# A change to a kernel

A Trainium2 kernel in Tile for eight cores. Each change is traced through the code before it is run; then its result is given, and at the end why.

## The inputs

From the reference program:

~~~python
kernel_name = 'mk_vit_tower_d1_tok_img4096_r4_60071d'
~~~

The reference program's inputs, by name, type and shape, before any split over the cores:

~~~text
x: bfloat16 [16, 128, 64, 2]
L0_tok_log_dt: bfloat16 [128]
L0_tok_B: bfloat16 [128, 64, 2]
L0_tok_inv_A_real: bfloat16 [128, 64]
L0_tok_A_imag: bfloat16 [128, 64]
L0_attn_wq: bfloat16 [4096, 1024]
L0_attn_wk: bfloat16 [1024, 1024]
L0_attn_wv: bfloat16 [1024, 1024]
L0_attn_wo: bfloat16 [1024, 4096]
L0_ffn_W: bfloat16 [1024, 1024]
L0_ffn_bias: bfloat16 [1024]
L0_ffn_A: bfloat16 [16, 16, 1024]
L0_ffn_Bf: bfloat16 [16, 1024, 16]
L0_ffn_coeffs: bfloat16 [16]
L0_ffn_scales: bfloat16 [16]
~~~

## The kernel

This version passes the check below. Parts that the changes do not touch are left out, as marked.

~~~python
# ... lines 1 to 4 stand in the diff
BF = mybir.dt.bfloat16
ACT = mybir.ActivationFunctionType
ALU = mybir.AluOpType
AX = mybir.AxisListType
R8 = ("core_a", "core_b", "hbm")
GROUPS = [list(range(8))]
MAGIC = 12582912.0
def input_shard_spec():
    return {
        "x": (None, R8, None, None),
        "L0_tok_log_dt": (R8,),
        "L0_tok_B": (R8, None, None),
        "L0_tok_inv_A_real": (R8, None),
        "L0_tok_A_imag": (R8, None),
        "L0_attn_wq": (R8, None),
        "L0_attn_wk": (R8, None),
        "L0_attn_wv": (R8, None),
        "L0_attn_wo": (R8, None),
        "L0_ffn_W": (R8, None),
        "L0_ffn_Bf": (None, R8, None),
    }
def _consts():
    import ml_dtypes
    p = np.arange(128)
    half = (p >= 64).astype(np.float64)
    inv = 1.0 / 10000.0 ** (np.arange(0, 128, 2, dtype=np.float64) / 128)
    ang = np.arange(128)[None, :] * inv[p % 64][:, None]
    cos = np.cos(ang)
    sin = np.sin(ang) * np.where(p < 64, -1.0, 1.0)[:, None]
    mask = np.where(np.arange(128)[None, :] <= p[:, None], 0.0, -1e30)
    f = np.zeros((128, 128 + 128 + 128 + 128 + 16 + 8), np.float32)
    f[:, 0:128] = np.arange(128)[None, :]
    f[:, 128:256] = cos
    f[:, 256:384] = sin
    f[:, 384:512] = mask
    f[:, 512:520] = 128.0 * np.arange(8)[None, :]
    f[:, 520:528] = 128.0 * np.arange(8)[None, :]
    k = 528
    f[:, k + 0] = np.where(half, 0.5, 0.25)
    f[:, k + 1] = np.where(half, 0.0, 0.25)
    f[:, k + 2] = np.where(half, 0.75, 0.0)
    f[:, k + 3] = np.where(half, 0.0, -1.0)
    f[:, k + 4] = np.where(half, 1.0, 0.0)
    f[:, k + 5] = 1e-5
    f[:, k + 6] = 0.25
    f[:, k + 7] = 1.0
    b = np.zeros((128, 256), np.float32)
    b[:, 0:128] = np.eye(128)
    b[:, 128:256] = 1.0 / 1024
# ... lines 54 to 59 stand in the diff
    cf_d = nc.inline_tensor(cf_np, name="cst_f")
    cb_d = nc.inline_tensor(cb_np, name="cst_b")
    with tc.sbuf_pool(name="const", bufs=1) as cp, tc.sbuf_pool(
        name="work", bufs=2
    ) as wp, tc.sbuf_pool(name="nat", bufs=3) as np_, tc.psum_pool(name="mm", bufs=4) as pmm, tc.psum_pool(
        name="sc", bufs=2
    ) as psc, tc.psum_pool(name="tr", bufs=2) as ptr:
        cf = cp.tile([128, 536], F32, name="cf")
        cb = cp.tile([128, 256], BF, name="cb")
        ident = cb[:, 0:128]
        ones = cb[:, 128:256]
        iota = cf[:, 0:128]
        K = 528
        wv_all = cp.tile([128, 8, 8, 128], BF, name="wv_all")
        wk_all = cp.tile([128, 8, 8, 128], BF, name="wk_all")
        wq_all = [cp.tile([128, 8, 8, 128], BF, name=f"wq_all{j}") for j in range(4)]
        wo_all = [cp.tile([128, 8, 8, 128], BF, name=f"wo_all{j}") for j in range(2)]
        xT = cp.tile([128, 8, 2, 8, 16], BF, name="xT")
        shared = [wv_all, wk_all, *wq_all, *wo_all, xT]
        prm_b = cp.tile([16, 320], BF, name="prm_b")
        ld_b = cp.tile([128, 16], BF, name="ld_b")
        xn = cp.tile([128, 2, 128], BF, name="xn")
        nc.sync.dma_start(out=cf[:], in_=cf_d[:, :])
        nc.scalar.dma_start(out=cb[:], in_=cb_d[:, :])
        nc.scalar.dma_start(out=ld_b[:], in_=ins["L0_tok_log_dt"][:].partition_broadcast(128))
        nc.sync.dma_start(out=prm_b[:, 0:64], in_=ins["L0_tok_inv_A_real"][:, :])
        nc.sync.dma_start(out=prm_b[:, 64:128], in_=ins["L0_tok_A_imag"][:, :])
        nc.sync.dma_start(out=prm_b[:, 128:256], in_=ins["L0_tok_B"][:, :, :].rearrange("h n r -> h (n r)"))
        nc.scalar.dma_start(
            out=xn[:],
            in_=ins["x"][:, :, :, :].rearrange("(t c) h n r -> (c h) t (n r)", t=2)
            if False
            else ins["x"][:, :, :, :].rearrange("c h n r -> (c h) (n r)").rearrange("(t p) f -> p t f", p=128),
        )
        nat = {}
        def load_nat(name, ap):
            t = np_.tile([128, 1024], BF, name="nat")
            nc.sync.dma_start(out=t[:], in_=ap)
            nat[name] = t
        bias_b = cp.tile([128, 1024], BF, name="bias_b")
        early = tc.sbuf_pool(name="early", bufs=1)
        ep = early.__enter__()
        dt = cp.tile([128, 16], F32, name="dt")
        S.activation(dt[:], ld_b[:], ACT.Exp)
        pt = psc.tile([128, 512], F32, name="sc")
        prm = ep.tile([128, 4, 16], F32, name="prm")
        srcs = [
            prm_b[:, 0:64],
            prm_b[:, 64:128],
            prm_b[:, 128:256].rearrange("h (n r) -> h n r", r=2)[:, :, 0],
            prm_b[:, 128:256].rearrange("h (n r) -> h n r", r=2)[:, :, 1],
        ]
        dup = ep.tile([16, 4, 2, 64], BF, name="dup")
        for i, s in enumerate(srcs):
            V.tensor_copy(dup[:, i, :, :], s.unsqueeze(1).to_broadcast([16, 2, 64]))
        for i in range(4):
            T.matmul(
                pt[:, i * 16 : (i + 1) * 16],
                lhsT=dup[:, i, :, :].rearrange("h a n -> h (a n)"),
                rhs=ident[0:16, 0:16],
                start=True,
                stop=True,
            )
        V.tensor_copy(prm[:].rearrange("p a h -> p (a h)"), pt[:, 0:64])
        ai, Br, Bi = prm[:, 1, :], prm[:, 2, :], prm[:, 3, :]
        sm = ep.tile([128, 24, 16], F32, name="sm")
        def s_(i):
            return sm[:, i, :]
        ar, dar, f0, E, t0, t1, rden = (s_(i) for i in range(7))
        S.activation(ar, prm[:, 0, :], ACT.Exp)
        V.tensor_scalar(ar, ar, -1.0, None, op0=ALU.mult)
        V.tensor_tensor(dar, ar, dt[:], op=ALU.mult)
        V.tensor_tensor(t0, ai, dt[:], op=ALU.mult)
        V.tensor_scalar(t0, t0, 1.0 / (2 * math.pi), None, op0=ALU.mult)
        V.tensor_scalar(t1, t0, MAGIC, MAGIC, op0=ALU.add, op1=ALU.subtract)
        V.tensor_tensor(f0, t0, t1, op=ALU.subtract)
        ph = ep.tile([128, 16, 128], F32, name="ph")
        pu = ep.tile([128, 16, 128], F32, name="pu")
        V.tensor_tensor(
            ph[:],
            f0.unsqueeze(2).to_broadcast([128, 16, 128]),
            iota.unsqueeze(1).to_broadcast([128, 16, 128]),
            op=ALU.mult,
        )
        V.tensor_scalar(pu[:], ph[:], cf[:, K : K + 1], MAGIC, op0=ALU.add, op1=ALU.add)
        V.scalar_tensor_tensor(
# ... lines 146 to 149 left out
            op0=ALU.subtract,
            op1=ALU.subtract,
# ... lines 152 to 154 left out
        V.tensor_tensor(
            pa[:, :, 0:16],
            f0.unsqueeze(2).to_broadcast([128, 16, 16]),
            cf[:, 512:528].unsqueeze(1).to_broadcast([128, 16, 16]),
            op=ALU.mult,
        )
        V.tensor_scalar(pa[:, :, 0:8], pa[:, :, 0:8], 0.25, None, op0=ALU.add)
        V.tensor_scalar(pa[:, :, 16], f0, cf[:, K + 1 : K + 2], None, op0=ALU.add)
        V.tensor_scalar(pa[:, :, 17], f0, cf[:, K + 2 : K + 3], None, op0=ALU.add)
        V.tensor_scalar(pau[:], pa[:], MAGIC, MAGIC, op0=ALU.add, op1=ALU.subtract)
        V.tensor_tensor(pa[:], pa[:], pau[:], op=ALU.subtract)
        mb = ep.tile([128, 16, 128], BF, name="mb")
        for h in range(16):
            S.activation(mb[:, h, :], iota, ACT.Exp, scale=dar[:, h : h + 1])
        ma = ep.tile([128, 16, 8], F32, name="ma")
        V.tensor_tensor(
            ma[:],
            dar.unsqueeze(2).to_broadcast([128, 16, 8]),
            cf[:, 512:520].unsqueeze(1).to_broadcast([128, 16, 8]),
            op=ALU.mult,
        )
        S.activation(ma[:], ma[:], ACT.Exp)
        S.activation(E, dar, ACT.Exp)
        vb = ep.tile([128, 16, 128], BF, name="vb")
        ph2pi = s_(20)[:, 0:1]
        V.tensor_scalar(ph2pi, cf[:, K : K + 1], 2 * math.pi, None, op0=ALU.mult)
        S.activation(pa[:], pa[:], ACT.Sin, scale=2 * math.pi)
        S.activation(vb[:], ph[:], ACT.Sin, scale=-2 * math.pi, bias=ph2pi)
        V.tensor_tensor(vb[:], vb[:], mb[:], op=ALU.mult)
        X1, X2, U1, U2, G1, G2 = (s_(i) for i in range(7, 13))
        V.tensor_tensor(X1, E, pa[:, :, 16], op=ALU.mult)
        V.tensor_scalar(X1, X1, cf[:, K + 3 : K + 4], None, op0=ALU.add)
        V.tensor_tensor(X2, E, pa[:, :, 17], op=ALU.mult)
        V.tensor_scalar(X2, X2, cf[:, K + 4 : K + 5], None, op0=ALU.add)
        V.tensor_tensor(t0, ar, ar, op=ALU.mult)
        V.tensor_tensor(t1, ai, ai, op=ALU.mult)
        V.tensor_tensor(t0, t0, t1, op=ALU.add)
        V.reciprocal(rden, t0)
        V.tensor_scalar(rden, rden, 2.0, None, op0=ALU.mult)
        def lin(o, a, p, b, q, op):
            V.tensor_tensor(t0, a, p, op=ALU.mult)
            V.tensor_tensor(t1, b, q, op=ALU.mult)
            V.tensor_tensor(o, t0, t1, op=op)
        lin(U1, X1, ar, X2, ai, ALU.add)
        lin(U2, X1, ai, X2, ar, ALU.subtract)
        V.tensor_tensor(U1, U1, rden, op=ALU.mult)
        V.tensor_tensor(U2, U2, rden, op=ALU.mult)
        lin(G1, Br, U1, Bi, U2, ALU.add)
        lin(G2, Br, U2, Bi, U1, ALU.subtract)
        W1 = cp.tile([128, 16, 8], BF, name="W1")
        W2 = cp.tile([128, 16, 8], BF, name="W2")
        wa = ep.tile([128, 4, 16, 8], F32, name="wa")
        ca, sa = pa[:, :, 0:8], pa[:, :, 8:16]
        g1b = G1.unsqueeze(2).to_broadcast([128, 16, 8])
        g2b = G2.unsqueeze(2).to_broadcast([128, 16, 8])
        V.tensor_tensor(wa[:, 0], g1b, ca, op=ALU.mult)
        V.tensor_tensor(wa[:, 1], g2b, sa, op=ALU.mult)
        V.tensor_tensor(wa[:, 2], g2b, ca, op=ALU.mult)
        V.tensor_tensor(wa[:, 3], g1b, sa, op=ALU.mult)
        V.tensor_tensor(wa[:, 0], wa[:, 0], wa[:, 1], op=ALU.add)
        V.tensor_tensor(wa[:, 2], wa[:, 2], wa[:, 3], op=ALU.subtract)
        V.tensor_tensor(W1[:], wa[:, 0], ma[:], op=ALU.mult)
        V.tensor_tensor(W2[:], wa[:, 2], ma[:], op=ALU.mult)
        xri = ep.tile([128, 2, 16, 16], BF, name="xri")
        xd = ep.tile([128, 2, 2, 2, 64], BF, name="xd")
        for t in range(2):
            for r in range(2):
                V.tensor_copy(
                    xd[:, t, r, :, :],
                    xn[:, t, :].rearrange("p (n r) -> p n r", r=2)[:, :, r].unsqueeze(1).to_broadcast([128, 2, 64]),
                )
        px = psc.tile([128, 512], F32, name="sc")
        for t in range(2):
            for r in range(2):
                T.matmul(
                    px[:, (r * 2 + t) * 128 : (r * 2 + t + 1) * 128],
                    lhsT=xd[:, t, r, :, :].rearrange("p a n -> p (a n)"),
                    rhs=ident,
                    start=True,
                    stop=True,
                )
        S.activation(
            xri[:].rearrange("p r h c -> p r c h"),
            px[:].rearrange("p (r c h) -> p r c h", r=2, c=16),
            ACT.Copy,
        )
        P12 = ep.tile([128, 2, 16, 8, 16], BF, name="P12", tag="pu")
        P1, P2 = P12[:, 0], P12[:, 1]
        for P, r, W in ((P1, 0, W1), (P2, 1, W2)):
            for a in range(2):
                hs = slice(a * 8, a * 8 + 8)
                V.tensor_tensor(
                    P[:, hs],
                    xri[:, r, hs].unsqueeze(2).to_broadcast([128, 8, 8, 16]),
                    W[:, hs].unsqueeze(3).to_broadcast([128, 8, 8, 16]),
                    op=ALU.mult,
                )
        for a in range(2):
            hs = slice(a * 8, a * 8 + 8)
            V.tensor_tensor(P1[:, hs], P1[:, hs], P2[:, hs], op=ALU.add)
        xs = ep.tile([128, 16, 8, 16], BF, name="xs")
        for q in range(4):
            pk = pmm.tile([128, 512], F32, name="mm")
            for i in range(4):
                h = q * 4 + i
                T.matmul(
                    pk[:, i * 128 : (i + 1) * 128],
                    lhsT=vb[:, h, :],
                    rhs=P1[:, h].rearrange("p a c -> p (a c)"),
                    start=True,
                    stop=True,
                )
            o = xs[:, :, :, q * 4 : q * 4 + 4]
            i_ = pk[:].rearrange("p (h a c) -> p c a h", h=4, a=8)
            if q % 2:
                V.tensor_copy(o, i_)
            else:
                S.activation(o, i_, ACT.Copy)
        def prep(name, centre, alt):
            w = nat[name]
            dst = np_.tile([128, 1024], BF, name="snd")
            if centre:
                nm = wp.tile([128, 1], F32, name="nmean")
                V.tensor_reduce(nm[:], w[:], axis=AX.X, op=ALU.add)
                V.tensor_scalar(nm[:], nm[:], -1.0 / 1024, None, op0=ALU.mult)
                V.tensor_scalar(w[:], w[:], nm[:], None, op0=ALU.add)
            p = ptr.tile([128, 1024], BF, name="tr")
            for a in range(8):
                T.transpose(p[:, a * 128 : (a + 1) * 128], w[:, a * 128 : (a + 1) * 128], ident)
            if alt:
                V.tensor_copy(dst[:], p[:])
# ... lines 286 to 352 stand in the diff
        V.tensor_tensor(mean[:], mean[:], mean[:], op=ALU.mult)
# ... lines 354 to 359 stand in the diff
            T.matmul(
                prt[:, c : c + 1],
                lhsT=rstd[0:1, c * 128 : (c + 1) * 128],
                rhs=cf[0:1, K + 7 : K + 8],
                start=True,
# ... lines 365 to 589 stand in the diff
~~~

## The check

Each version is built for the chip and then run in the instruction-level simulator with its race detector on. The run must end, and the outputs must be finite and agree with the reference within bounds. A version can fail by a data race, a semaphore race, a deadlock, NaN or inf, wrong values, a read of memory that it has not written, or a refusal by the build. The simulator fills memory that was never written with NaN and refuses most reads of bytes that still belong to an earlier tile. Tile gives a tile its slot at its first write; tiles of one tag take their slots in the order in which the code first writes them, while other ready work may be reordered; a deadlock over slots is found when the kernel is built.

## Change 1, to the kernel above

~~~diff
--- before.py
+++ after.py
@@ -1,4 +1,5 @@
 import math
+from contextlib import ExitStack
 import numpy as np
 from concourse import mybir
 F32 = mybir.dt.float32
@@ -54,6 +55,7 @@
     return f, b.astype(ml_dtypes.bfloat16)
 def kernel(tc, ins, outs):
     nc = tc.nc
+    ctx = ExitStack()
     V, S, G, T = nc.vector, nc.scalar, nc.gpsimd, nc.tensor
     out = outs[0]
     cf_np, cb_np = _consts()
@@ -286,67 +288,95 @@
             else:
                 S.activation(dst[:], p[:], ACT.Copy)
             return dst
-        sems = []
         def ag(cc, k, dst, src):
             inc = cc.remote_dma_broadcast_einops(
                 dst[:].rearrange("p r a o -> p r (a o)"), src[:], remote_sem=cc.sems[k], repeat="R p f -> S p R f"
             )
-            sems.append((cc.sems[k], inc, dst))
+            cc.wait_inc(cc.sems[k], inc, acquire=[dst[:]])
         with tc.collective(replica_groups=GROUPS, shared_outs=[t[:] for t in shared], sems=9) as cc:
+            load_nat("wk", ins["L0_attn_wk"][:, :])
             load_nat("wv", ins["L0_attn_wv"][:, :])
-            load_nat("wk", ins["L0_attn_wk"][:, :])
-            ag(cc, 0, wv_all, prep("wv", True, 0))
+            ag(cc, 0, wk_all, prep("wk", True, 1))
             inc = cc.remote_dma_broadcast_einops(
                 xT[:].rearrange("p r c a h -> p r (c a h)"),
                 xs[:].rearrange("p (s c) a h -> p s (c a h)", s=8),
                 remote_sem=cc.sems[1],
                 rearrange="R p s f -> s p R f",
             )
-            sems.append((cc.sems[1], inc, xT))
-            ag(cc, 2, wk_all, prep("wk", True, 1))
+            cc.wait_inc(cc.sems[1], inc, acquire=[xT[:]])
+            ag(cc, 2, wv_all, prep("wv", True, 0))
             for j in range(4):
                 load_nat(f"wq{j}", ins["L0_attn_wq"][j * 128 : (j + 1) * 128, :])
                 ag(cc, 3 + j, wq_all[j], prep(f"wq{j}", True, j % 2))
             for j in range(2):
                 load_nat(f"wo{j}", ins["L0_attn_wo"][:, j * 1024 : (j + 1) * 1024])
                 ag(cc, 7 + j, wo_all[j], prep(f"wo{j}", False, j % 2))
-            for sem, inc, dst in sems:
-                cc.wait_inc(sem, inc, acquire=[dst[:]])
         early.__exit__(None, None, None)
         late = tc.sbuf_pool(name="late", bufs=1)
         lp = late.__enter__()
-        latew = tc.sbuf_pool(name="latew", bufs=2)
-        lw = latew.__enter__()
+        lw = ctx.enter_context(tc.sbuf_pool(name="latew", bufs=2))
+        l3 = ctx.enter_context(tc.sbuf_pool(name="late3", bufs=3))
+        l4 = ctx.enter_context(tc.sbuf_pool(name="late4", bufs=4))
+        ET = mybir.EngineType
+        ctx.enter_context(tc.manual_schedule(engines={ET.PE, ET.Activation, ET.DVE, ET.Pool}))
+        A_n = lp.tile([128, 2, 1024], BF, name="A_n")
+        nc.sync.dma_start(out=A_n[:], in_=ins["L0_ffn_A"][:, :, :].rearrange("(t e) r d -> (e r) t d", t=2))
+        Bf_n = lp.tile([128, 16, 16], BF, name="Bf_n")
+        nc.sync.dma_start(out=Bf_n[:], in_=ins["L0_ffn_Bf"][:, :, :].rearrange("e o r -> o e r"))
+        wer = lp.tile([128, 4], BF, name="wer")
+        for t in range(2):
+            for i, nm in enumerate(("L0_ffn_coeffs", "L0_ffn_scales")):
+                nc.sync.dma_start(
+                    out=wer[:, 2 * i + t : 2 * i + t + 1],
+                    in_=ins[nm][8 * t : 8 * t + 8].unsqueeze(1).to_broadcast([8, 16]).unsqueeze(2),
+                )
+        nc.sync.dma_start(out=bias_b[:], in_=ins["L0_ffn_bias"][:].partition_broadcast(128))
+        for nm, ap in (
+            ("wo2", ins["L0_attn_wo"][:, 2048:3072]),
+            ("wo3", ins["L0_attn_wo"][:, 3072:4096]),
+            ("ww", ins["L0_ffn_W"][:, :]),
+        ):
+            load_nat(nm, ap)
         xc = cp.tile([128, 8, 2, 8, 16], BF, name="xc")
-        for c in range(2):
-            V.tensor_copy(xc[:, :, c], xT[:, :, c].rearrange("p r a h -> p a r h"))
-        xsq = lp.tile([128, 8, 256], BF, name="xsq", tag="hN")
         xcf = xc[:].rearrange("p a c r h -> p a (c r h)")
+        xsq = lp.tile([128, 8, 256], BF, name="xsq")
+        V.tensor_copy(xc[:, :, 0], xT[:, :, 0].rearrange("p r a h -> p a r h"))
+        S.activation(xc[:, :, 1], xT[:, :, 1].rearrange("p r a h -> p a r h"), ACT.Copy)
         V.tensor_tensor(xsq[:], xcf, xcf, op=ALU.mult)
-        pst = psc.tile([128, 512], F32, name="sc")
-        def xtok(t, a, c=None):
-            if t is xsq:
-                return t[:, a, :]
-            if c is None:
-                return xcf[:, a, :]
-            return xcf[:, a, c * 128 : (c + 1) * 128]
-        Vt = cp.tile([128, 2, 1024], BF, name="Vt")
-        pvs = []
-        for c in range(2):
-            for q in range(2):
-                p = pmm.tile([128, 512], F32, name="mm")
+        cosr = cp.tile([128, 2, 128], F32, name="cosr")
+        sinr = cp.tile([128, 2, 128], BF, name="sinr")
+        cos2 = cosr[:].rearrange("p c s -> p (c s)").unsqueeze(1).to_broadcast([128, 2, 256])
+        sin2 = sinr[:].rearrange("p c s -> p (c s)").unsqueeze(1).to_broadcast([128, 2, 256])
+        def two(ap):
+            return ap.rearrange("p (k t) -> p k t", k=2)
+        def project(w, g0, direct=False):
+            p = pmm.tile([128, 512], F32, name="mm")
+            for i in range(2):
                 for a in range(8):
                     T.matmul(
-                        p[:],
-                        lhsT=xtok(xc, a, c),
-                        rhs=wv_all[:, q * 4 : q * 4 + 4, a, :],
+                        p[:, i * 256 : (i + 1) * 256],
+                        lhsT=w[:, g0 + i, a, :],
+                        rhs=xT[:, :, :, a, :].rearrange("p r c h -> p c r h") if direct else xcf[:, a, :],
                         start=a == 0,
                         stop=a == 7,
                     )
-                pvs.append((c, q, p))
-        for i, src in enumerate((xc, xsq)):
+            return p
+        def rope(dst, p):
+            qs = lw.tile([128, 512], BF, name="qs")
+            S.activation(qs[0:64, :], p[64:128, :], ACT.Copy)
+            S.activation(qs[64:128, :], p[0:64, :], ACT.Copy)
+            m1 = lw.tile([128, 512], BF, name="m1")
+            V.tensor_tensor(two(m1[:]), two(p[:]), cos2, op=ALU.mult)
+            V.tensor_tensor(two(qs[:]), two(qs[:]), sin2, op=ALU.mult)
+            G.tensor_tensor(dst, qs[:], m1[:], op=ALU.add)
+        Kt = cp.tile([128, 8, 256], BF, name="Kt")
+        def kdst(g):
+            return Kt[:, g : g + 2, :].rearrange("p g t -> p (g t)")
+        pk = [project(wk_all, 0, True), project(wk_all, 2, True)]
+        pst = psc.tile([128, 512], F32, name="sc")
+        for i, src in enumerate((xcf, xsq)):
             for a in range(8):
-                T.matmul(pst[:, i * 256 : (i + 1) * 256], lhsT=ones, rhs=xtok(src, a), start=a == 0, stop=a == 7)
+                T.matmul(pst[:, i * 256 : (i + 1) * 256], lhsT=ones, rhs=src[:, a, :], start=a == 0, stop=a == 7)
         rstd = cp.tile([128, 256], F32, name="rstd")
         mean = cp.tile([128, 256], F32, name="mean")
         V.tensor_copy(mean[:], pst[:, 0:256])
@@ -354,6 +384,15 @@
         V.tensor_tensor(rstd[:], pst[:, 256:512], mean[:], op=ALU.subtract)
         S.activation(rstd[:], rstd[:], ACT.Ln, bias=cf[:, K + 5 : K + 6])
         S.activation(rstd[:], rstd[:], ACT.Exp, scale=-0.5)
+        V.tensor_tensor(
+            cosr[:], rstd[:].rearrange("p (c s) -> p c s", c=2),
+            cf[:, 128:256].unsqueeze(1).to_broadcast([128, 2, 128]), op=ALU.mult,
+        )
+        V.tensor_tensor(
+            sinr[:], rstd[:].rearrange("p (c s) -> p c s", c=2),
+            cf[:, 256:384].unsqueeze(1).to_broadcast([128, 2, 128]), op=ALU.mult,
+        )
+        pk += [project(wk_all, 4), project(wk_all, 6)]
         rT = cp.tile([128, 2], F32, name="rT")
         prt = psc.tile([128, 512], F32, name="sc")
         for c in range(2):
@@ -365,225 +404,269 @@
                 stop=True,
             )
         V.tensor_copy(rT[:], prt[:, 0:2])
-        cosr = cp.tile([128, 2, 128], F32, name="cosr")
-        sinr = cp.tile([128, 2, 128], BF, name="sinr")
-        V.tensor_tensor(
-            cosr[:], rstd[:].rearrange("p (c s) -> p c s", c=2),
-            cf[:, 128:256].unsqueeze(1).to_broadcast([128, 2, 128]), op=ALU.mult,
-        )
-        V.tensor_tensor(
-            sinr[:], rstd[:].rearrange("p (c s) -> p c s", c=2),
-            cf[:, 256:384].unsqueeze(1).to_broadcast([128, 2, 128]), op=ALU.mult,
-        )
-        for c, q, p in pvs:
-            S.activation(Vt[:, c, q * 512 : (q + 1) * 512], p[:], ACT.Copy, scale=rT[:, c : c + 1])
-        def rope(dst, p):
-            qs = lw.tile([128, 512], BF, name="qs")
-            S.activation(qs[0:64, :], p[64:128, :], ACT.Copy)
-            S.activation(qs[64:128, :], p[0:64, :], ACT.Copy)
-            m1 = lw.tile([128, 512], BF, name="m1")
-            V.tensor_tensor(
-                m1[:].rearrange("p (k t) -> p k t", k=2),
-                p[:].rearrange("p (k t) -> p k t", k=2),
-                cosr[:].rearrange("p c s -> p (c s)").unsqueeze(1).to_broadcast([128, 2, 256]),
-                op=ALU.mult,
-            )
-            V.tensor_tensor(
-                qs[:].rearrange("p (k t) -> p k t", k=2),
-                qs[:].rearrange("p (k t) -> p k t", k=2),
-                sinr[:].rearrange("p c s -> p (c s)").unsqueeze(1).to_broadcast([128, 2, 256]),
-                op=ALU.mult,
-            )
-            V.tensor_tensor(dst, qs[:], m1[:], op=ALU.add)
-        def project(dst, w, g0):
-            p = pmm.tile([128, 512], F32, name="mm")
-            for i in range(2):
+        for i in range(4):
+            rope(kdst(2 * i), pk[i])
+        Vt = cp.tile([128, 2, 1024], BF, name="Vt")
+        for c in range(2):
+            for q in range(2):
+                p = pmm.tile([128, 512], F32, name="mm")
                 for a in range(8):
                     T.matmul(
-                        p[:, i * 256 : (i + 1) * 256],
-                        lhsT=w[:, g0 + i, a, :],
-                        rhs=xtok(xc, a),
+                        p[:],
+                        lhsT=xcf[:, a, c * 128 : (c + 1) * 128],
+                        rhs=wv_all[:, q * 4 : q * 4 + 4, a, :],
                         start=a == 0,
                         stop=a == 7,
                     )
-            rope(dst, p)
-        Kt = cp.tile([128, 8, 256], BF, name="Kt")
-        for g in range(0, 8, 2):
-            project(Kt[:, g : g + 2, :].rearrange("p g t -> p (g t)"), wk_all, g)
+                S.activation(Vt[:, c, q * 512 : (q + 1) * 512], p[:], ACT.Copy, scale=rT[:, c : c + 1])
         attnT = lp.tile([128, 8, 4, 256], BF, name="attnT")
         scl = 1.0 / math.sqrt(128.0)
-        def attend(j, g0, c, Q):
+        units = [(j, g) for j in range(4) for g in (0, 2, 4, 6)]
+        N = len(units)
+        pq, Qs, PR, SU, PT, PO = {}, {}, {}, {}, {}, {}
+        def proj(u):
+            j, g = units[u]
+            pq[u] = project(wq_all[j], g)
+        def ropeq(u):
+            Qs[u] = l4.tile([128, 512], BF, name="Q")
+            rope(Qs[u][:], pq.pop(u))
+        def blk(i, c):
+            return slice(i * 256 + c * 128, i * 256 + c * 128 + 128)
+        IC = [(i, c) for i in range(2) for c in range(2)]
+        def scores(u):
+            j, g = units[u]
             ps = psc.tile([128, 512], F32, name="sc")
-            for i in range(4):
+            Q = Qs.pop(u)
+            for i, c in IC:
                 T.matmul(
-                    ps[:, i * 128 : (i + 1) * 128],
-                    lhsT=Q[:, i, c * 128 : (c + 1) * 128],
-                    rhs=Kt[:, g0 + i, c * 128 : (c + 1) * 128],
+                    ps[:, blk(i, c)],
+                    lhsT=Q[:, blk(i, c)],
+                    rhs=Kt[:, g + i, c * 128 : (c + 1) * 128],
                     start=True,
                     stop=True,
                 )
-            s = lw.tile([128, 4, 128], F32, name="s")
-            V.tensor_tensor(
-                s[:],
-                ps[:].rearrange("p (i k) -> p i k", i=4),
-                cf[:, 384:512].unsqueeze(1).to_broadcast([128, 4, 128]),
-                op=ALU.add,
-            )
-            mx = wp.tile([128, 4], F32, name="mx")
-            V.tensor_reduce(mx[:], s[:], axis=AX.X, op=ALU.max)
-            V.tensor_scalar(mx[:], mx[:], -scl, None, op0=ALU.mult)
-            pr = lw.tile([128, 4, 128], BF, name="pr")
-            sums = wp.tile([128, 4], F32, name="sums")
-            for i in range(4):
+            return ps
+        def softmax(u, ps):
+            s = lw.tile([128, 512], F32, name="s")
+            mx = l3.tile([128, 4], F32, name="mx")
+            pr = l3.tile([128, 512], BF, name="pr")
+            su = l3.tile([128, 4], F32, name="su")
+            for n, (i, c) in enumerate(IC):
+                V.tensor_tensor_reduce(
+                    out=s[:, blk(i, c)],
+                    in0=ps[:, blk(i, c)],
+                    in1=cf[:, 384:512],
+                    scale=-scl,
+                    scalar=3.0e38,
+                    op0=ALU.add,
+                    op1=ALU.min,
+                    accum_out=mx[:, n : n + 1],
+                )
+            for n, (i, c) in enumerate(IC):
                 S.activation(
-                    pr[:, i, :], s[:, i, :], ACT.Exp, scale=scl, bias=mx[:, i : i + 1], accum_out=sums[:, i : i + 1]
-                )
-            V.reciprocal(sums[:], sums[:])
-            for i in range(4):
-                V.tensor_scalar(pr[:, i, :], pr[:, i, :], sums[:, i : i + 1], None, op0=ALU.mult)
+                    pr[:, blk(i, c)], s[:, blk(i, c)], ACT.Exp, scale=-1.0, bias=mx[:, n : n + 1],
+                    accum_out=su[:, n : n + 1],
+                )
+            PR[u], SU[u] = pr, su
+        def normalise(u):
+            su = SU.pop(u)
+            V.reciprocal(su[:], su[:])
+            for n, (i, c) in enumerate(IC):
+                b = PR[u][:, blk(i, c)]
+                V.tensor_scalar(b, b, su[:, n : n + 1], None, op0=ALU.mult)
+        def transpose(u):
             pT = ptr.tile([128, 1024], BF, name="tr")
-            for i in range(4):
-                T.transpose(pT[:, i * 128 : (i + 1) * 128], pr[:, i, :], ident)
-            prT = lw.tile([128, 512], BF, name="prT")
-            V.tensor_copy(prT[:], pT[:, 0:512])
+            pr = PR.pop(u)
+            for i, c in IC:
+                T.transpose(pT[:, blk(i, c)], pr[:, blk(i, c)], ident)
+            PT[u] = l3.tile([128, 512], BF, name="prT")
+            V.tensor_copy(PT[u][:], pT[:, 0:512])
+        def pv(u):
+            j, g = units[u]
             po = psc.tile([128, 512], F32, name="sc")
-            for i in range(4):
-                g = g0 + i
+            pT = PT.pop(u)
+            for i, c in IC:
                 T.matmul(
-                    po[:, i * 128 : (i + 1) * 128],
-                    lhsT=Vt[:, c, g * 128 : (g + 1) * 128],
-                    rhs=prT[:, i * 128 : (i + 1) * 128],
+                    po[:, blk(i, c)],
+                    lhsT=Vt[:, c, (g + i) * 128 : (g + i + 1) * 128],
+                    rhs=pT[:, blk(i, c)],
                     start=True,
                     stop=True,
                 )
-            S.activation(
-                attnT[:, g0 : g0 + 4, j, c * 128 : (c + 1) * 128],
-                po[:].rearrange("p (i q) -> p i q", i=4),
-                ACT.Copy,
-            )
-        def second():
-            A_n = lp.tile([128, 2, 1024], BF, name="A_n")
-            nc.sync.dma_start(out=A_n[:], in_=ins["L0_ffn_A"][:, :, :].rearrange("(t e) r d -> (e r) t d", t=2))
-            Bf_n = lp.tile([128, 16, 16], BF, name="Bf_n")
-            nc.sync.dma_start(out=Bf_n[:], in_=ins["L0_ffn_Bf"][:, :, :].rearrange("e o r -> o e r"))
-            wer = lp.tile([128, 4], BF, name="wer")
-            for t in range(2):
-                for i, nm in enumerate(("L0_ffn_coeffs", "L0_ffn_scales")):
-                    nc.sync.dma_start(
-                        out=wer[:, 2 * i + t : 2 * i + t + 1],
-                        in_=ins[nm][8 * t : 8 * t + 8].unsqueeze(1).to_broadcast([8, 16]).unsqueeze(2),
-                    )
-            nc.sync.dma_start(out=bias_b[:], in_=ins["L0_ffn_bias"][:].partition_broadcast(128))
+            PO[u] = po
+        def out_copy(u):
+            j, g = units[u]
+            S.activation(attnT[:, g : g + 2, j, :], two(PO.pop(u)[:]), ACT.Copy)
+        cc3 = {}
+        def open2():
             for j in (2, 3):
                 wo_all.append(cp.tile([128, 8, 8, 128], BF, name=f"wo_all{j}", tag=("wv_all", "wk_all")[j - 2]))
-            ww_all = cp.tile([128, 8, 8, 128], BF, name="ww_all", tag="wq_all0")
-            with tc.collective(
-                replica_groups=GROUPS, shared_outs=[wo_all[2][:], wo_all[3][:], ww_all[:]], sems=3
-            ) as cc:
-                sems.clear()
-                for j in (2, 3):
-                    load_nat(f"wo{j}", ins["L0_attn_wo"][:, j * 1024 : (j + 1) * 1024])
-                    ag(cc, j - 2, wo_all[j], prep(f"wo{j}", False, j % 2))
-                load_nat("ww", ins["L0_ffn_W"][:, :])
-                wern = lp.tile([128, 2], F32, name="wern")
-                V.tensor_tensor(wern[:], wer[:, 0:2], wer[:, 2:4], op=ALU.mult)
-                BwT = lp.tile([128, 2, 128], BF, name="BwT")
-                for t in range(2):
-                    p = ptr.tile([128, 1024], BF, name="tr")
-                    T.transpose(p[:, 0:128], Bf_n[:, 8 * t : 8 * t + 8, :].rearrange("o e r -> o (e r)"), ident)
-                    V.tensor_scalar(BwT[:, t, :], p[:, 0:128], wern[:, t : t + 1], None, op0=ALU.mult)
-                s_ww = np_.tile([128, 1024], BF, name="snd")
-                for q in range(2):
-                    p = psc.tile([128, 512], F32, name="sc")
-                    for i in range(4):
-                        a = q * 4 + i
-                        o = p[:, i * 128 : (i + 1) * 128]
-                        T.matmul(o, lhsT=nat["ww"][:, a * 128 : (a + 1) * 128], rhs=ident, start=True, stop=False)
-                        for t in range(2):
-                            T.matmul(
-                                o, lhsT=A_n[:, t, a * 128 : (a + 1) * 128], rhs=BwT[:, t, :], start=False, stop=t == 1
-                            )
-                    V.tensor_copy(s_ww[:, q * 512 : (q + 1) * 512], p[:])
-                ag(cc, 2, ww_all, s_ww)
-                for sem, inc, dst in sems:
-                    cc.wait_inc(sem, inc, acquire=[dst[:]])
-            return ww_all
-        for j in range(4):
-            if j == 1:
-                ww_all = second()
-            for g0 in (0, 4):
-                Q = lw.tile([128, 4, 256], BF, name="Q")
-                for i in (0, 2):
-                    project(Q[:, i : i + 2, :].rearrange("p g t -> p (g t)"), wq_all[j], g0 + i)
-                for c in range(2):
-                    attend(j, g0, c, Q)
-        hN = lp.tile([128, 2, 1024], BF, name="hN", tag="hN")
-        for c in range(2):
+            cc3["ww"] = cp.tile([128, 8, 8, 128], BF, name="ww_all", tag="wq_all0")
+            cc3["cm"] = tc.collective(
+                replica_groups=GROUPS, shared_outs=[wo_all[2][:], wo_all[3][:], cc3["ww"][:]], sems=3
+            )
+            cc3["cc"] = cc3["cm"].__enter__()
+        def wo_piece(j):
+            ag(cc3["cc"], j - 2, wo_all[j], prep(f"wo{j}", False, j % 2))
+        BwT = lp.tile([128, 2, 128], BF, name="BwT")
+        def lora():
+            wern = lp.tile([128, 2], F32, name="wern")
+            V.tensor_tensor(wern[:], wer[:, 0:2], wer[:, 2:4], op=ALU.mult)
+            for t in range(2):
+                p = ptr.tile([128, 1024], BF, name="tr")
+                T.transpose(p[:, 0:128], Bf_n[:, 8 * t : 8 * t + 8, :].rearrange("o e r -> o (e r)"), ident)
+                V.tensor_scalar(BwT[:, t, :], p[:, 0:128], wern[:, t : t + 1], None, op0=ALU.mult)
+        def ww_piece():
+            s_ww = np_.tile([128, 1024], BF, name="snd")
+            for q in range(2):
+                p = psc.tile([128, 512], F32, name="sc")
+                for i in range(4):
+                    a = q * 4 + i
+                    o = p[:, i * 128 : (i + 1) * 128]
+                    T.matmul(o, lhsT=nat["ww"][:, a * 128 : (a + 1) * 128], rhs=ident, start=True, stop=False)
+                    for t in range(2):
+                        T.matmul(o, lhsT=A_n[:, t, a * 128 : (a + 1) * 128], rhs=BwT[:, t, :], start=False, stop=t == 1)
+                V.tensor_copy(s_ww[:, q * 512 : (q + 1) * 512], p[:])
+            ag(cc3["cc"], 2, cc3["ww"], s_ww)
+            cc3["cm"].__exit__(None, None, None)
+        pw = {}
+        CH = [(jj, g) for jj in range(4) for g in range(8)]
+        def wo_mm(c, q, n):
+            if n == 0:
+                pw[c, q] = pmm.tile([128, 512], F32, name="mm")
+            jj, g = CH[n]
+            T.matmul(
+                pw[c, q][:],
+                lhsT=attnT[:, g, jj, c * 128 : (c + 1) * 128],
+                rhs=wo_all[g // 2][:, q * 4 : q * 4 + 4, (g % 2) * 4 + jj, :],
+                start=n == 0,
+                stop=False,
+            )
+        def residual(c, q):
+            for i in range(4):
+                a = q * 4 + i
+                T.matmul(
+                    pw[c, q][:, i * 128 : (i + 1) * 128],
+                    lhsT=xcf[:, a, c * 128 : (c + 1) * 128],
+                    rhs=ident,
+                    start=False,
+                    stop=i == 3,
+                )
+        early_wo = [(0, q, n) for q in range(2) for n in range(24)]
+        def fill(k):
+            for _ in range(min(k, len(early_wo))):
+                wo_mm(*early_wo.pop(0))
+        proj(0)
+        proj(1)
+        ropeq(0)
+        proj(2)
+        ropeq(1)
+        for u in range(N + 3):
+            if u < N:
+                ps = scores(u)
+            if 0 <= u - 2 < N:
+                transpose(u - 2)
+            if 0 <= u - 3 < N:
+                out_copy(u - 3)
+            if u + 2 < N:
+                ropeq(u + 2)
+            if u < N:
+                softmax(u, ps)
+            if 0 <= u - 1 < N:
+                normalise(u - 1)
+            if u + 3 < N:
+                proj(u + 3)
+            else:
+                fill(8 if u < N else 12)
+            if u == 2:
+                open2()
+                wo_piece(2)
+            elif u == 4:
+                wo_piece(3)
+            elif u == 5:
+                lora()
+            elif u == 6:
+                ww_piece()
+            if 0 <= u - 2 < N:
+                pv(u - 2)
+        ww_all = cc3["ww"]
+        fill(99)
+        for q in range(2):
+            for n in range(24, 32):
+                wo_mm(0, q, n)
+            residual(0, q)
+        tail = cp.tile([128, 8192], BF, name="tail", tag="wq_all3")
+        x2a = lp.tile([128, 2, 1024], BF, name="x2a", tag="A_n")
+        og = [cp.tile([128, 8, 1024], BF, name=f"og{c}", tag=f"wq_all{c + 1}") for c in range(2)]
+        st, mv, rs, h2b = {}, {}, {}, {}
+        def stats(c, q):
+            if q == 0:
+                st[c] = wp.tile([128, 2, 6], F32, name="st")
+            V.bn_stats(st[c][:, q, :], pw[c, q][:])
+        def norm2(c):
+            mv = wp.tile([128, 2], F32, name="mv")
+            V.bn_aggr(mv[:], st[c][:])
+            rs = wp.tile([128, 1], F32, name="rs")
+            S.activation(rs[:], mv[:, 1:2], ACT.Ln, bias=cf[:, K + 5 : K + 6])
+            S.activation(rs[:], rs[:], ACT.Exp, scale=-0.5)
+            for q in range(2):
+                V.tensor_scalar(
+                    x2a[:, c, q * 512 : (q + 1) * 512], pw[c, q][:], mv[:, 0:1], rs[:],
+                    op0=ALU.subtract, op1=ALU.mult,
+                )
+            h2b[c] = tail[:, c * 2048 : (c + 1) * 2048].bitcast(F32)
+            for q in range(2):
+                qs = slice(q * 512, q * 512 + 512)
+                V.tensor_tensor(h2b[c][:, qs], pw[c, q][:], bias_b[:, qs], op=ALU.add)
+        def x2t(c):
             p = ptr.tile([128, 1024], BF, name="tr")
             for a in range(8):
-                T.transpose(p[:, a * 128 : (a + 1) * 128], xtok(xc, a, c), ident)
-            V.tensor_copy(hN[:, c, :], p[:])
-        if True:
-            tail = cp.tile([128, 8192], BF, name="tail", tag="wq_all3")
-            x2a = lp.tile([128, 2, 1024], BF, name="x2a", tag="A_n")
-            og = [cp.tile([128, 8, 1024], BF, name=f"og{c}", tag=f"wq_all{c + 1}") for c in range(2)]
-            with tc.collective(replica_groups=GROUPS, shared_outs=[o[:] for o in og], sems=2) as cc2:
-                for c in range(2):
-                    h2 = tail[:, c * 2048 : (c + 1) * 2048].bitcast(F32)
-                    for q in range(2):
-                        p = pmm.tile([128, 512], F32, name="mm")
-                        n = 0
-                        for half in range(4):
-                            for i in range(8):
-                                chunk = half * 8 + i
-                                T.matmul(
-                                    p[:],
-                                    lhsT=attnT[:, chunk // 4, chunk % 4, c * 128 : (c + 1) * 128],
-                                    rhs=wo_all[half][:, q * 4 : q * 4 + 4, i, :],
-                                    start=n == 0,
-                                    stop=n == 31,
-                                )
-                                n += 1
-                        V.tensor_tensor(
-                            h2[:, q * 512 : (q + 1) * 512], p[:], hN[:, c, q * 512 : (q + 1) * 512], op=ALU.add
-                        )
-                    st = wp.tile([128, 2, 6], F32, name="st")
-                    mv = wp.tile([128, 2], F32, name="mv")
-                    for q in range(2):
-                        V.bn_stats(st[:, q, :], h2[:, q * 512 : (q + 1) * 512])
-                    V.bn_aggr(mv[:], st[:])
-                    rs = wp.tile([128, 1], F32, name="rs")
-                    S.activation(rs[:], mv[:, 1:2], ACT.Ln, bias=cf[:, K + 5 : K + 6])
-                    S.activation(rs[:], rs[:], ACT.Exp, scale=-0.5)
-                    x2 = x2a[:, c, :]
-                    V.tensor_scalar(x2, h2, mv[:, 0:1], rs[:], op0=ALU.subtract, op1=ALU.mult)
-                    V.tensor_tensor(h2, h2, bias_b[:], op=ALU.add)
-                    p = ptr.tile([128, 1024], BF, name="tr")
-                    for a in range(8):
-                        T.transpose(p[:, a * 128 : (a + 1) * 128], x2[:, a * 128 : (a + 1) * 128], ident)
-                    x2T = tail[:, 4096 + c * 1024 : 5120 + c * 1024].rearrange("p (a t) -> p a t", a=8)
-                    S.activation(tail[:, 4096 + c * 1024 : 5120 + c * 1024], p[:], ACT.Copy)
-                    os_ = tail[:, 6144 + c * 1024 : 7168 + c * 1024]
-                    for q in range(2):
-                        p = pmm.tile([128, 512], F32, name="mm")
-                        for a in range(8):
-                            T.matmul(
-                                p[:],
-                                lhsT=x2T[:, a, :],
-                                rhs=ww_all[:, q * 4 : q * 4 + 4, a, :],
-                                start=a == 0,
-                                stop=a == 7,
-                            )
-                        V.tensor_tensor(
-                            os_[:, q * 512 : (q + 1) * 512], p[:], h2[:, q * 512 : (q + 1) * 512], op=ALU.add
-                        )
-                    inc = cc2.remote_dma_broadcast_einops(
-                        og[c][:], os_, remote_sem=cc2.sems[c], repeat="R p f -> S p R f"
-                    )
-                    cc2.wait_inc(cc2.sems[c], inc, acquire=[og[c][:]])
-                    eng = nc.sync if c == 0 else nc.scalar
-                    eng.dma_start(
-                        out=out[:, :, :].rearrange("(r c) t d -> c t r d", c=2)[c], in_=og[c][:]
-                    )
-        latew.__exit__(None, None, None)
+                T.transpose(p[:, a * 128 : (a + 1) * 128], x2a[:, c, a * 128 : (a + 1) * 128], ident)
+            for q in range(2):
+                b = 4096 + c * 1024 + q * 512
+                S.activation(tail[:, b : b + 512], p[:, q * 512 : (q + 1) * 512], ACT.Copy)
+        def ffn(c, q):
+            x2T = tail[:, 4096 + c * 1024 : 5120 + c * 1024].rearrange("p (a t) -> p a t", a=8)
+            os_ = tail[:, 6144 + c * 1024 + q * 512 : 6656 + c * 1024 + q * 512]
+            p = psc.tile([128, 512], F32, name="sc")
+            for a in range(8):
+                T.matmul(
+                    p[:], lhsT=x2T[:, a, :], rhs=ww_all[:, q * 4 : q * 4 + 4, a, :], start=a == 0, stop=a == 7
+                )
+            V.tensor_tensor(os_, p[:], h2b[c][:, q * 512 : (q + 1) * 512], op=ALU.add)
+            return os_
+        engs = [nc.sync, nc.scalar]
+        with tc.collective(replica_groups=GROUPS, shared_outs=[o[:] for o in og], sems=4) as cc2:
+            def send(c, q, os_):
+                k = c * 2 + q
+                qs = slice(q * 512, q * 512 + 512)
+                inc = cc2.remote_dma_broadcast_einops(
+                    og[c][:, :, qs], os_, remote_sem=cc2.sems[k], repeat="R p f -> S p R f"
+                )
+                cc2.wait_inc(cc2.sems[k], inc, acquire=[og[c][:, :, qs]])
+                engs[k % 2].dma_start(
+                    out=out[:, :, qs].rearrange("(r c) t d -> c t r d", c=2)[c], in_=og[c][:, :, qs]
+                )
+            stats(0, 0)
+            stats(0, 1)
+            for n in range(32):
+                wo_mm(1, 0, n)
+            residual(1, 0)
+            norm2(0)
+            stats(1, 0)
+            x2t(0)
+            for n in range(32):
+                wo_mm(1, 1, n)
+            residual(1, 1)
+            stats(1, 1)
+            o = ffn(0, 0)
+            norm2(1)
+            send(0, 0, o)
+            o = ffn(0, 1)
+            send(0, 1, o)
+            x2t(1)
+            for q in range(2):
+                o = ffn(1, q)
+                send(1, q, o)
+        ctx.close()
         late.__exit__(None, None, None)
~~~

### Trace

1. The diff in order.
   - The `ExitStack` import and `ctx` are new names.
   - `ag` now calls `cc.wait_inc` at once instead of filling `sems`. K and V swap places: `wk_all` on semaphore 0, `xT` on 1, `wv_all` on 2.
   - After `early` closes, `late`, `latew` (bufs 2), `late3` (bufs 3) and `late4` (bufs 4) open, then `manual_schedule` over PE, Activation, DVE and Pool.
   - FFN loads move up. `xsq` loses tag `hN`, and `hN` is removed.
   - `project` returns its PSUM tile, and `rope` ends with an add on GpSimd.
   - Attention becomes 16 units in a software pipeline, with `tensor_tensor_reduce` for the row maximum.
   - The second collective is entered at u=2 and left at u=6.
   - Output projection accumulates in `pw`, and the residual goes through PE.
   - The last collective has 4 semaphores and sends halves.

2. Immediate waits. Can a core wait for a peer that waits for it? Wait k needs send k from every peer, and `inc = cc.remote_dma_broadcast_einops(...)` stands directly before `cc.wait_inc(...)`. Send k needs local work (`prep`, or `xs` for k = 1) and earlier waits, not wait k, so no cycle shows here. Nine semaphores take indices 0, 1, 2, 3..6 and 7..8, each used once. The later collectives use 0..2 of 3 and 0..3 of 4.

3. PSUM `mm`, 4 slots. K takes four tiles, and `rope(kdst(2 * i), pk[i])` reads all four before V allocates. Q holds at most three: before the loop pq0..pq2 are made and 0 and 1 are roped; at u=0 `ropeq(2)` precedes `proj(3)`. The last `proj(15)` is at u=12 and its rope at u=13, before `fill(8)` opens `pw[0,0]`. Four `pw` tiles then fill the four slots, with no later allocation from that pool.

4. PSUM `sc`, 2 slots. The order is ps0, ps1, ps2, po0, ps3, po1. At u=3, `scores(3)` takes the slot of ps2, whose `softmax(2)` came at u=2; po1 takes the slot of po0 after `out_copy(0)`. At u=6, `ww_piece` takes the slots of po3 (copied in the same trip) and ps6 (softmax already written). At u=17, po15 follows `out_copy(14)`. No request waits for a later instruction. `mm` 4, `sc` 2 and `tr` 2 make 8 banks.

5. SBUF rings. `pr` has 3 slots, and at softmax(u) only u-1 is older, since `transpose(u-2)` has run. `Q` has 4 with two or three live. `nat` holds wo2, wo3 and ww in three slots until their use at u=2, 4 and 6. Slot deadlock is closed.

6. Does softmax keep its meaning? With `op0=ALU.add`, scale -scl and `op1=ALU.min`, s = -scl*(score+mask) and `mx` = -scl*max. The exponent `scale=-1.0, bias=mx` gives scl*(score-max). A masked entry is about +8.8e28 in s and becomes exp(-8.8e28)=0. The start 3.0e38 is finite in fp32. The Trainium skill does not say whether that builder call multiplies by scale after op0; the names suggest it.

7. Early output projection. n=0..23 have jj 0..2, which are units 0..11. At u=13 n=0..7 use units 0..3; at u=15 n=16..23 use units 8..11, and `out_copy(11)` ran at u=14. The weight index `wo_all[g // 2]`, `(g % 2) * 4 + jj` equals the old half and i: chunk 13 gives g=3, jj=1, half 1, i=5 both ways. Do the residual matmuls add? The first matmul covers all 512 columns with start, and the rest have start=False. The PSUM page of the Trainium skill says such a write accumulates where the bit is set, so they add.

8. Operands and tag reuse. `G.tensor_tensor(dst, qs[:], m1[:])` touches SBUF only, which the rule that GpSimd cannot reach PSUM requires. DVE reads at most one PSUM tensor in each new instruction. `ww_all` takes wq_all0 after `proj(3)` at u=0; `tail` takes wq_all3 after u=12. The tail's regions end at 4096, 6144 and 8192 and do not overlap.

9. Last collective. `engs[1]` is the ACT queue, so the store of (0,1) sits before the copies of `x2t(1)`. It waits on peers' (0,1) sends, which each peer issues before its own wait. This is a stall, not a cycle.

10. Space. The changed pools grow, so the total is formed per partition in bytes.
   - const: cf 2144, cb 512, eight weights 131072, xT, xc, Kt and Vt 16384, prm_b 640, ld_b 32, xn 512, bias_b 2048, dt 64, W1 and W2 512, rstd and mean 2048, cosr 1024, sinr 512, rT 32. Sum 157536. The tiles `tail`, `og`, `wo_all2/3` and `ww_all` reuse tags.
   - nat: 3×2048 for `nat` and 3×2048 for `snd`, 12288.
   - work before: nmean, mx, sums, mv and rs 64 each, st 128, so 448. After: mx and sums leave, 320.
   - late, both versions: xsq 4096, attnT 16384, A_n 4096, Bf_n 512, wer 32, wern 32, BwT 512, so 25664.
   - latew before: qs 2048, m1 2048, s 4096, pr 2048, prT 2048, Q 4096, so 16384.
   - After: latew 8192 (qs, m1, s); late3 6336 (pr 3072, prT 3072, mx 96, su 96); late4 4096. Sum 18624.

11. Totals. Before: 157536+12288+448+25664+16384 = 212320. After: 157536+12288+320+25664+18624 = 214432. The SBUF page of the Trainium skill gives 224 KiB active less 16 KiB descriptor scratch, 212992 bytes. The old version fits with 672 bytes over; the new one exceeds it by 1440. Could a block have left memory meanwhile? `early` closes before `late` in both versions, and const, work and nat stay open throughout. The dropped hN tag saves nothing, as xsq still takes 4096 in the same pool. The third slots of `pr` and `prT` are the growth. The limit is written as approximate, so the refusal rests on that carve-out being in force.

12. Weighing. Semaphores, slot order, PSUM groups, indices and softmax algebra close. The standing fault is SBUF space: the four late pools are open together above const, work and nat, and the sum passes 208 KiB by 1440 bytes. It would be met at the build, before any instruction runs. Should the true limit be looser, the riskiest access is the early `wo_mm` read of `attnT`, closed by `out_copy(u - 3)` preceding `fill`. The forecast is that the build refuses the kernel for lack of space.

Verdict before the run: the build refuses it (chance of passing: 36 in 100).

### Result

The version was refused by the build.

~~~text
ValueError: Not enough space for pool "late4" with 4 kb per partition, max_allocated=0 in MemoryType.SB. There was 2.4375 kb per partition left
Pool allocated at kernel.py:354
~~~

## Trying a fix

Steps 10 and 11 found this: `late4` wants 4 kb for `Q` and 2.4375 kb is left, so the true shortfall is 1600 bytes. `xsq` is dead before `Vt` is first written and has its size; sharing one slot frees 4096 bytes and keeps every pipeline depth.

~~~diff
--- before.py
+++ after.py
@@ -407,5 +407,5 @@
         for i in range(4):
             rope(kdst(2 * i), pk[i])
-        Vt = cp.tile([128, 2, 1024], BF, name="Vt")
+        Vt = lp.tile([128, 2, 1024], BF, name="Vt", tag="xsq")
         for c in range(2):
             for q in range(2):
~~~

`const` shrinks by 4096 bytes while `late` stays the same size, so `late4` should fit with about 2.4375 kb over. The first `Vt` copy now waits for the `ones` matmuls over `xsq`, which precede it in PE order and already feed `rT`, so no cycle arises. The remaining risk is a fault that the build refusal hid: the manual order, the `tensor_tensor_reduce` semantics or the `pw` groups. Chance of passing: 72 in 100.

The patched version passed the check.

The run confirms that the pools now fit; the patched version was not run on a chip. The patch cures the fault for the check and gives up nothing that the change set out to do. `Vt` now depends on the release of `xsq`, but its copies already waited through `rT` for the same matmuls. Fewer slots for `Q` and `prT` would be another place to save.

## Why change 1 failed

All pools open at one time must fit in a partition together, each tag counted with all its slots. The build's message applies that rule, and the tile sizes come from the code. The pools already placed and the room left give a budget of 212832 bytes. The kernel before the change stayed within it, at 212320, because its late tiles had at most two slots each.

On a chip. The build refuses this version, so no program exists and nothing reaches a chip.

The trace in hindsight. The forecast was right. Steps 10 and 11 decided it, and their pool sums recount correctly.

Step 11, "exceeds it by 1440", is true only against the page's 212992, and step 12 repeats the figure; the first try gives the build's shortfall. Step 11's "fits with 672 bytes over" is likewise 512 by the build's budget. The printed code does not locate the difference of 160 bytes. Step 11's "are the growth" covers 2048 of 2112 bytes; moving the small statistics tiles adds the other 64.

Step 2, "and earlier waits", is false for the first collective: `cc.wait_inc` here holds no engine and that collective's sends read no acquired buffer, so a later send there does not need it.

Step 6 rested on a guess about where `tensor_tensor_reduce` applies its scale. The patched version keeps that call and passed, which settles the doubt for the simulator. The message also settles that the space limit is in force.

To carry over. When a change adds a pool, a tile or a slot and the earlier total lies near the limit, add up every pool open at once in padded bytes, slots included. Then ask which large tile is dead before another is first written, and how many slots the loop order really needs.
